# A change to a kernel

A Trainium2 kernel in raw Bass. Each change is traced through the code before it is run; then its result is given, and at the end why.

## The inputs

From the reference program:

~~~python
kernel_name = 'mk_conv_preact_d4_conv_nchw1024_r4_d78267'
~~~

The reference program's inputs, by name, type and shape:

~~~text
x: float32 [8, 256, 32, 32]
L0_conv_in_proj_w: float32 [768, 256]
L0_conv_in_proj_b: float32 [768]
L0_conv_dw_w: float32 [256, 1, 3]
L0_conv_dw_b: float32 [256]
L0_conv_dbc_w: float32 [34, 256]
L0_conv_dbc_b: float32 [34]
L0_conv_A_log: float32 [2, 8]
L0_conv_Dparam: float32 [2]
L0_conv_mobius: float32 [2, 4]
L0_conv_out_proj_w: float32 [256, 256]
L0_conv_out_proj_b: float32 [256]
L1_conv_gate_w: float32 [8, 256]
L1_conv_w1: float32 [8, 256, 256]
L1_conv_w2: float32 [8, 256, 256]
L1_conv_w3: float32 [8, 256, 256]
L2_conv_ow1: float32 [512, 256, 3, 3]
L2_conv_ob1: float32 [512]
L2_conv_w1: float32 [64, 256, 1, 1]
L2_conv_g1: float32 [64]
L2_conv_b1: float32 [64]
L2_conv_m1: float32 [64]
L2_conv_v1: float32 [64]
L2_conv_ow2: float32 [128, 64, 3, 3]
L2_conv_ob2: float32 [128]
L2_conv_w2: float32 [64, 64, 3, 3]
L2_conv_g2: float32 [64]
L2_conv_b2: float32 [64]
L2_conv_m2: float32 [64]
L2_conv_v2: float32 [64]
L2_conv_ow3: float32 [128, 64, 3, 3]
L2_conv_ob3: float32 [128]
L2_conv_w3: float32 [256, 64, 1, 1]
L2_conv_g3: float32 [256]
L2_conv_b3: float32 [256]
L2_conv_m3: float32 [256]
L2_conv_v3: float32 [256]
L3_conv_weights: float32 [256, 64]
~~~

## The kernel

This version passes the check below. Parts that the changes do not touch are left out, as marked.

~~~python
from contextlib import ExitStack
import concourse.bass as bass
from concourse import mybir
F32 = mybir.dt.float32
BF16 = mybir.dt.bfloat16
F32R = mybir.dt.float32r
ALU = mybir.AluOpType
ACT = mybir.ActivationFunctionType
AX = mybir.AxisListType.X
P = 128
B = 8
C = 256
KC = C // P
SIDE = 32
N = SIDE * SIDE
NT = N // P
HALF = 512
NH = N // HALF
PAD = SIDE + 2
HEADS = 2
S = 8
ROWS = 3 * S
DBC = 1 + 2 * S
E = 8
CM = 64
BLK = 32
# ... lines 27 to 32 stand in the diff
    def __init__(self, nc, ctx, tag):
        self.nc, self.ctx, self.tag, self.sems = nc, ctx, tag, {}
    def sb(self, name, shape, dt=F32):
        return self.ctx.enter_context(self.nc.sbuf_tensor(f"{self.tag}_{name}", shape, dt))
    def sem(self, name):
        if name not in self.sems:
            self.sems[name] = self.ctx.enter_context(self.nc.semaphore(f"{self.tag}_{name}"))
        return self.sems[name]
    def clear(self):
        for s in self.sems.values():
            self.nc.gpsimd.sem_clear(s)
        self.nc.all_engine_barrier()
class Chain:
    def __init__(self, eng, sem):
        self.eng, self.sem, self.n = eng, sem, 0
    def __call__(self, ins):
# ... lines 49 to 55 stand in the diff
        link(ins)
# ... lines 57 to 81 stand in the diff
    return nc.vector.tensor_scalar(out, x, moments[:, k, 3:4], moments[:, k, 7:8], ALU.subtract, ALU.mult)
def split_vector(nc, link, parts, full, rest):
    link(nc.vector.tensor_copy(parts[0], full))
    link(nc.vector.tensor_tensor(rest, full, parts[0], ALU.subtract))
    link(nc.vector.tensor_copy(parts[1], rest))
    return nc.vector.tensor_tensor(parts[2], rest, parts[1], ALU.subtract)
def image(ap, b):
    return ap[bass.ds(b, 1), :, :].rearrange("a (k p) n -> (a p) k n", p=P)
def build_scan_layer(nc, t, ps, xcur):
    with ExitStack() as ctx:
        st = Stage(nc, ctx, "l0")
        sem = st.sem
# ... lines 94 to 96 left out
        average = st.sb("average", [P, P])
        ident = st.sb("ident", [P, P])
        minus_half = st.sb("minus_half", [P, 4])
# ... lines 100 to 109 left out
        with ExitStack() as own:
# ... lines 111 to 124 left out
            loaded, chain = so.sem("loaded"), so.sem("chain")
            loads = [
# ... lines 127 to 130 left out
            cols = [(zx, "col_x"), (zy, "col_y"), (token, "col_token")]
# ... lines 132 to 145 left out
            with nc.Block() as block:
                n_loads = len(loads) + len(cols) + len(rest)
                @block.sync
                def _(sp):
                    for dst, src in loads:
                        sp.dma_start(dst[:, 0:src.shape[-1]], src).then_inc(loaded, 16)
                    for dst, name in cols:
                        sp.dma_start(dst[:, N:N + NT], t[name]).then_inc(loaded, 16)
                    for dst, src in rest:
                        sp.dma_start(dst, src).then_inc(loaded, 16)
                    sp.wait_ge(loaded, 16 * n_loads)
                @block.scalar
                def _(act):
                    act.wait_ge(loaded, 16 * n_loads)
                    nc.scalar.activation(decay[:, :, :], decay[:, :, :], ACT.Exp).then_inc(so.sem("decay_exp"), 1)
                @block.gpsimd
                def _(pool):
                    nc.gpsimd.memset(minus_half[:, :], -0.5).then_inc(so.sem("const"), 1)
                    nc.gpsimd.memset(ones[:, :], 1.0).then_inc(so.sem("const"), 1)
                    nc.gpsimd.memset(sc[:, :, 5], 0.5).then_inc(so.sem("const"), 1)
                    pool.wait_ge(so.sem("const"), 3)
                    pool.wait_ge(so.sem("det"), 1)
                    nc.gpsimd.tensor_tensor(sc[:, :, 4], sc[:, :, 4], sc[:, :, 5], ALU.pow).then_inc(so.sem("root"), 1)
                @block.vector
                def _(dve):
                    link = Chain(dve, chain)
                    tt, ts, stt = nc.vector.tensor_tensor, nc.vector.tensor_scalar, nc.vector.scalar_tensor_tensor
                    dve.wait_ge(so.sem("const"), 3)
                    dve.wait_ge(loaded, 16 * n_loads)
# ... lines 175 to 230 left out
                def _(pe):
                    pe.wait_ge(so.sem("const"), 3)
                    for h in range(HEADS):
                        pe.wait_ge(so.sem("diag_ready"), h + 1)
                        for c_ in range(NT):
                            ins = nc.tensor.matmul(ps[:, c_ * P:(c_ + 1) * P], ones[:, :], diag[:, c_, :],
                                                   start=True, stop=True)
                        ins.then_inc(so.sem("ranks_used"), 1)
# ... lines 239 to 241 left out
        stats = st.sb("stats", [P, KC, 6 * NH])
        moments = st.sb("moments", [P, KC, 8])
# ... lines 244 to 249 left out
        rows = st.sb("rows", [P, NT, HEADS, ROWS])
# ... lines 251 to 260 left out
        with nc.Fori(0, B) as b:
            with nc.Block() as block:
                @block.sync
                def _(sp):
                    sp.dma_start(x[:, :, :], image(t["x"], b)).then_inc(sem("x_loaded"), 16)
                    sp.wait_ge(sem("new_x"), KC)
                    sp.dma_start(image(xcur, b), x[:, :, :]).then_inc(sem("stored"), 16)
                    sp.wait_ge(sem("stored"), 16)
# ... lines 269 to 283 left out
                def _(act):
                    link = Chain(act, sem("act_chain"))
                    parts = [ssm[:, 0, 1:N + 1], ssm[:, 1, 1:N + 1], res[:, 0, :], res[:, 1, :], gate[:, 0, :], gate[:, 1, :]]
                    for m in range(6):
                        act.wait_ge(sem("projected"), m + 1)
                        lo = (m % 2) * N
                        nc.scalar.activation(parts[m], ps[:, lo:lo + N], ACT.Silu,
                                             bias=in_b[:, m:m + 1]).then_inc(sem("part_ready"), 1)
                        if m in (2, 3):
                            k = m - 2
                            act.wait_ge(sem("conv_ready"), k + 1)
                            nc.scalar.activation(xf[:, k, :], xf[:, k, :], ACT.Silu,
                                                 bias=dw_b[:, k:k + 1]).then_inc(sem("xf_ready"), 1)
# ... lines 297 to 304 left out
                    nc.scalar.activation(rows[:, :, :, 0:S], rows[:, :, :, 0:S], ACT.Exp).then_inc(sem("decay_ready"), 1)
# ... lines 306 to 317 left out
                    for m in range(KC):
                        act.wait_ge(sem("out_projected"), m + 1)
                        lo = m * N
                        nc.scalar.activation(xf[:, m, :], ps[:, lo:lo + N], ACT.Silu,
                                             bias=out_b[:, m:m + 1]).then_inc(sem("out_ready"), 1)
                @block.vector
                def _(dve):
                    link = Chain(dve, sem("dve_chain"))
                    tt, ts, stt = nc.vector.tensor_tensor, nc.vector.tensor_scalar, nc.vector.scalar_tensor_tensor
                    dve.wait_ge(sem("x_loaded"), 16)
                    norm_stats_vector(nc, dve, st, link, x, stats, moments, ps[:, 7 * HALF:8 * HALF])
                    for k in range(KC):
                        normalise(nc, xn[:, k, :], x[:, k, :], moments, k).then_inc(sem("xn_ready"), 1)
# ... lines 331 to 336 left out
                            ALU.add).then_inc(sem("conv_ready"), 1)
# ... lines 338 to 408 left out
                    pe.wait_ge(sem("xn_ready"), KC)
# ... lines 410 to 494 left out
def build_expert_layer(nc, t, ps, src, dst):
    with ExitStack() as ctx:
        st = Stage(nc, ctx, "l1")
        sem = st.sem
# ... lines 499 to 503 left out
        average = st.sb("average", [P, P])
        ident = st.sb("ident", [P, P], BF16)
        minus_half = st.sb("minus_half", [P, 4])
# ... lines 507 to 509 left out
        stats = st.sb("stats", [P, KC, 6 * NH])
        moments = st.sb("moments", [P, KC, 8])
# ... lines 512 to 523 left out
        loads = [
# ... lines 525 to 531 left out
        with nc.Block() as block:
            @block.sync
            def _(sp):
                for to, of in loads:
                    sp.dma_start(to, of).then_inc(sem("loaded"), 16)
                sp.wait_ge(sem("loaded"), 16 * len(loads))
            @block.gpsimd
            def _(pool):
                nc.gpsimd.memset(minus_half[:, :], -0.5).then_inc(sem("const"), 1)
                pool.wait_ge(sem("const"), 1)
        st.clear()
        steps = [(j, e, f) for j in range(NH) for e in range(E) for f in range(KC)]
        with nc.Fori(0, B) as b:
            with nc.Block() as block:
                @block.sync
                def _(sp):
                    sp.dma_start(x[:, :, :], image(src, b)).then_inc(sem("x_loaded"), 16)
                    sp.wait_ge(sem("new_x"), NH * KC)
                    sp.dma_start(image(dst, b), x[:, :, :]).then_inc(sem("stored"), 16)
                    sp.wait_ge(sem("stored"), 16)
                @block.gpsimd
                def _(pool):
                    norm_stats_pool(nc, pool, st, moments, minus_half)
                @block.scalar
                def _(act):
                    act.wait_ge(sem("shifted"), 1)
                    nc.scalar.activation(prob[:, :, :], prob[:, :, :], ACT.Exp).then_inc(sem("exped"), 1)
                    act.wait_ge(sem("comb_turned"), 1)
                    nc.scalar.activation(comb_t[:, :], ps[0:3 * E, 0:N], ACT.Copy).then_inc(sem("comb_t_ready"), 1)
                    for i, (j, e, f) in enumerate(steps):
                        act.wait_ge(sem("up_ready"), i + 1)
                        if i >= 2:
                            act.wait_ge(sem("hid_ready"), i - 1)
                        nc.scalar.activation(act1[:, i % 2, :], ps[:, (i % 2) * HALF:(i % 2 + 1) * HALF],
                                             ACT.Gelu).then_inc(sem("gelu_ready"), 1)
                @block.vector
                def _(dve):
                    link = Chain(dve, sem("dve_chain"))
# ... lines 570 to 572 left out
                    dve.wait_ge(sem("x_loaded"), 16)
                    norm_stats_vector(nc, dve, st, link, x, stats, moments, ps[:, 7 * HALF:8 * HALF])
                    for k in range(KC):
                        normalise(nc, xn[:, k, :], x[:, k, :], moments, k).then_inc(sem("xn_ready"), 1)
# ... lines 577 to 579 left out
                    tt(prob[:, :, :], logits, spread(best[:, :, 0]), ALU.subtract).then_inc(sem("shifted"), 1)
# ... lines 581 to 617 left out
                def _(pe):
                    norm_stats_tensor(nc, pe, st, moments, average, ps[:, 7 * HALF:8 * HALF])
                    pe.wait_ge(sem("xn_ready"), KC)
# ... lines 621 to 663 left out
            st.clear()
class Coordinates:
# ... lines 666 to 668 left out
    def vector(self, nc, link, i, off, bias, grid):
        stt, ts = nc.vector.scalar_tensor_tensor, nc.vector.tensor_scalar
        high, low = (self.parts2[:, i % 2, j, :] for j in range(2))
        link(stt(self.pos[:, :], off, bias, grid, ALU.add, ALU.add))
        link(ts(self.pos[:, :], self.pos[:, :], 0.0, float(SIDE - 1), ALU.max, ALU.min))
        link(nc.vector.tensor_copy(high, self.pos[:, :]))
        return nc.vector.tensor_tensor(low, self.pos[:, :], high.bitcast(F32), ALU.subtract)
    def stored(self, q, i):
        return self.parts2[q * BLK:(q + 1) * BLK, i % 2, :, :].bitcast(F32)
def padded_rows(pad, j, tap):
# ... lines 679 to 746 stand in the diff
                        lo = (i % 2) * N
                        col = 2 * k + y
                        co.vector(nc, link, i, ps[:, lo:lo + N], ob[:, col:col + 1], grid[:, y, :])\
                          .then_inc(sem("coords_ready"), 1)
# ... lines 751 to 767 stand in the diff
    with ExitStack() as ctx:
        st = Stage(nc, ctx, tag)
        sem = st.sem
        spread_f = st.sb("spread_f", [P, NG, P])
        spread = st.sb("spread", [P, NG, P], F32R)
        fold = st.sb("fold", [P, NG, BLK])
        index = st.sb("index", [P, 1])
        coord = st.sb("coord", [P, SETS, UNITS, N], F32R)
# ... lines 776 to 780 left out
        loads = [(spread_f[:, :, :], t["sel_spread"]), (fold[:, :, :], t["sel_fold"]), (index[:, :], t["minus_index"])]
        with nc.Block() as block:
            @block.sync
            def _(sp):
                for dst, src in loads:
                    sp.dma_start(dst, src).then_inc(sem("loaded"), 16)
            @block.vector
            def _(dve):
                dve.wait_ge(sem("loaded"), 16 * len(loads))
                nc.vector.tensor_copy(spread[:, :, :], spread_f[:, :, :]).then_inc(sem("spread_const"), 1)
                dve.wait_ge(sem("spread_const"), 1)
            @block.gpsimd
            def _(pool):
                nc.gpsimd.memset(img[:, :, :, :], 0.0).then_inc(sem("const"), 1)
                pool.wait_ge(sem("const"), 1)
# ... lines 796 to 799 left out
        with nc.Fori(0, blocks // (SETS * UNITS)) as turn:
            n0 = turn * (SETS * UNITS)
            with nc.Block() as block:
                @block.sync
                def _(sp):
                    for s in range(SETS):
                        sp.dma_start(coord[:, s, :, :].bitcast(F32), coords[bass.ds(n0 + s * UNITS, UNITS), :, :, :, :]
                                     .rearrange("a y s p n -> (y s p) a n")).then_inc(sem(f"coord_loaded{s}"), 16)
                        src = dense[bass.ds((n0 + s * UNITS) * BLK, UNITS * BLK), :]\
                            .rearrange("(g c) (i j) -> c i g j", c=4, j=SIDE)
                        for c in range(4):
                            sp.dma_start(img[c * SIDE:(c + 1) * SIDE, s, :, c * SIDE:(c + 1) * SIDE],
                                         src[c]).then_inc(sem(f"img_loaded{s}"), 16)
                    for r in range(SETS * NH):
                        s, j = divmod(r, NH)
                        sp.wait_ge(sem("res_ready"), r + 1)
                        sp.dma_start(gathered[bass.ds((n0 + s * UNITS) * BLK, P), j * HALF:(j + 1) * HALF],
                                     res[:, r % 2, :]).then_inc(sem(f"stored{r}"), 16)
                    for r in range(SETS * NH):
                        sp.wait_ge(sem(f"stored{r}"), 16)
                @block.scalar
                def _(act):
                    def evacuate(r):
                        act.wait_ge(sem("folded"), NG * (r + 1))
                        if r >= 2:
                            act.wait_ge(sem(f"stored{r - 2}"), 16)
                        nc.scalar.activation(res[:, r % 2, :], ps[:, (6 + r % 2) * HALF:(7 + r % 2) * HALF],
                                             ACT.Copy).then_inc(sem("res_ready"), 1)
                    for i in range(n):
                        act.wait_ge(sem("spread_ready"), i + 1)
# ... lines 830 to 832 left out
                        nc.scalar.activation(wts[:, i % WB, :, :].rearrange("p y n -> p (y n)"), ps[:, lo:lo + 2 * HALF],
                                             ACT.Abs, bias=index[:, 0:1]).then_inc(sem("distance_ready"), 1)
# ... lines 835 to 853 left out
                def _(pe):
                    def spread_step(i):
# ... lines 856 to 865 left out
                        ins.then_inc(sem("spread_ready"), 1)
                    def rows_step(i):
                        s, j, g, u = steps[i]
                        if i % (per * NH) == 0:
                            pe.wait_ge(sem(f"img_loaded{s}"), 64)
                        pe.wait_ge(sem("weights_ready"), i + 1)
                        if i >= 2:
                            pe.wait_ge(sem("weighted"), i - 1)
                        lo = (4 + i % 2) * HALF
                        nc.tensor.matmul(ps[:, lo:lo + HALF], img[:, s, u * NG + g, :], wts[:, i % WB, 0, :], start=True,
                                         stop=True).then_inc(sem("rows_summed"), 1)
                    def fold_steps(q):
                        r, g = divmod(q, NG)
                        pe.wait_ge(sem("weighted"), UNITS * (q + 1))
                        if g == 0 and r >= 2:
                            pe.wait_ge(sem("res_ready"), r - 1)
                        lo = (6 + r % 2) * HALF
                        for u in range(UNITS):
                            ins = nc.tensor.matmul(ps[u * BLK:(u + 1) * BLK, lo:lo + HALF], fold[:, g, :],
                                                   prod[:, (UNITS * q + u) % PB, :], start=(g == 0), stop=(g == NG - 1))
                        ins.then_inc(sem("folded"), 1)
# ... lines 887 to 895 stand in the diff
            st.clear()
def batch_norm_setup(nc, dve, link, sem, cols, out, minus_half):
    link(nc.vector.tensor_scalar(out[:, 2], cols[:, 3], BN_EPS, None, ALU.add))
    nc.vector.tensor_scalar(out[:, 2], out[:, 2], 1.0, None, ALU.mult).then_inc(sem("bn_var"), 1)
    dve.wait_ge(sem("bn_root"), 1)
# ... lines 901 to 925 stand in the diff
            @block.sync
# ... lines 927 to 994 stand in the diff
        st = Stage(nc, ctx, "l3")
        sem = st.sem
        w3 = st.sb("w3", [CM, C])
        wide = st.sb("wide", [P, KC, C])
        cols = st.sb("cols", [P, 4, KC])
        bn = st.sb("bn", [P, 4, KC])
        average = st.sb("average", [P, P])
        minus_half = st.sb("minus_half", [P, 4])
        x = st.sb("x", [P, KC, N])
        xn = st.sb("xn", [P, KC, N])
        stats = st.sb("stats", [P, KC, 6 * NH])
        moments = st.sb("moments", [P, KC, 8])
        h = st.sb("h", [CM, N])
        r = st.sb("r", [P, KC, N])
        loads = [
            (w3[:, :], t["w_4"]), (wide[:, :, :], t["wide"].rearrange("(k p) o -> p k o", p=P)),
            (cols[:, :, :], t["bn3"]), (average[:, :], t["average"]),
        ]
        with nc.Block() as block:
            @block.sync
            def _(sp):
                for dst, src in loads:
                    sp.dma_start(dst, src).then_inc(sem("loaded"), 16)
                sp.wait_ge(sem("loaded"), 16 * len(loads))
            @block.gpsimd
            def _(pool):
                nc.gpsimd.memset(minus_half[:, :], -0.5).then_inc(sem("const"), 1)
                pool.wait_ge(sem("const"), 1)
                pool.wait_ge(sem("bn_var"), 1)
                nc.gpsimd.tensor_tensor(bn[:, 3], bn[:, 2], minus_half[:, 0:KC], ALU.pow).then_inc(sem("bn_root"), 1)
            @block.vector
            def _(dve):
                dve.wait_ge(sem("loaded"), 16 * len(loads))
                link = Chain(dve, sem("dve_chain"))
                batch_norm_setup(nc, dve, link, sem, cols, bn, minus_half)
        st.clear()
        with nc.Fori(0, B) as b:
            with nc.Block() as block:
                @block.sync
                def _(sp):
                    sp.dma_start(h[:, :], gathered[bass.ds(b * CM, CM), :]).then_inc(sem("h_loaded"), 16)
                    sp.dma_start(x[:, :, :], image(xcur, b)).then_inc(sem("x_loaded"), 16)
                    sp.wait_ge(sem("new_x"), KC)
                    sp.dma_start(image(out, b), x[:, :, :]).then_inc(sem("stored"), 16)
                    sp.wait_ge(sem("stored"), 16)
                @block.gpsimd
                def _(pool):
                    norm_stats_pool(nc, pool, st, moments, minus_half)
                @block.scalar
                def _(act):
                    for m in range(KC):
                        act.wait_ge(sem("wide_ready"), m + 1)
                        nc.scalar.activation(r[:, m, :], ps[:, m * N:(m + 1) * N], ACT.Relu, bias=bn[:, 1, m:m + 1],
                                             scale=bn[:, 0, m:m + 1]).then_inc(sem("relu_ready"), 1)
                @block.vector
                def _(dve):
                    link = Chain(dve, sem("dve_chain"))
                    tt = nc.vector.tensor_tensor
                    dve.wait_ge(sem("x_loaded"), 16)
# ... lines 1054 to 1057 left out
                    for k in range(KC):
                        normalise(nc, xn[:, k, :], x[:, k, :], moments, k).then_inc(sem("xn_ready"), 1)
# ... lines 1060 to 1063 left out
                def _(pe):
# ... lines 1065 to 1072 left out
                    pe.wait_ge(sem("xn_ready"), KC)
# ... lines 1074 to 1081 left out
LAYERS = "0123"
def kernel_program(nc, t, out):
    with ExitStack() as ctx:
        def dram(name, shape, dt=F32):
            return nc.dram_tensor(name, shape, dt, kind="Internal").ap()
        ps = ctx.enter_context(nc.psum_tensor("ps", [P, 8 * HALF], F32))
        xcur = dram("xcur", (B, C, N))
# ... lines 1089 to 1092 left out
        dense = dram("dense", (B * C, N))
        gathered = dram("gathered", (B * C, N))
        coords = dram("coords", (B * C // BLK, 2, 2, BLK, N))
        src = t["x"] if LAYERS == "23" else xcur
# ... lines 1097 to 1106 left out
def constants():
# ... lines 1108 to 1127 left out
    return {
# ... lines 1129 to 1134 left out
        "below": (p[None, :] < p[:, None]).astype(np.float32),
        "average": (p[None, :] // 8 == p[:, None] // 8).astype(np.float32) / 8,
        "ident": np.eye(P, dtype=np.float32),
        "sel_rows": ones_bf16(sel_rows),
    }
def kernel(**inputs):
    import numpy as np
    import concourse.bacc as bacc
    from concourse import mybir as _mybir
    from concourse.bass_utils import run_bass_kernel_spmd as _run
    nc = bacc.Bacc("TRN2", target_bir_lowering=False, num_devices=1)
    a = {k: np.asarray(v) for k, v in inputs.items()}
    sent = {
        "x": a["x"].reshape(B, C, N),
        "in_w": a["L0_conv_in_proj_w"].T, "out_w": a["L0_conv_out_proj_w"].T, "dbc_w": a["L0_conv_dbc_w"].T,
    }
    for name, key in (("in_b", "L0_conv_in_proj_b"), ("out_b", "L0_conv_out_proj_b"), ("dw_b", "L0_conv_dw_b")):
# ... lines 1152 to 1167 stand in the diff
        sent[f"bn{n}"] = v if n < 3 else v.reshape(KC, P, 4).transpose(1, 2, 0)
    lw = a["L3_conv_weights"]
    wide = np.zeros((C, C), lw.dtype)
    o, u = np.arange(C)[:, None], np.arange(lw.shape[1])[None, :]
    wide[(o * 32 + u) % C, np.broadcast_to(o, lw.shape)] = lw
    sent["wide"] = wide
    sent.update(constants())
    arrays, t = {}, {}
    for name, v in sent.items():
        v = np.ascontiguousarray(v)
        arrays[f"in_{name}"] = v
        t[name] = nc.dram_tensor(f"in_{name}", v.shape, _mybir.dt.from_np(v.dtype), kind="ExternalInput").ap()
    out = nc.dram_tensor("out_0", (B, C, N), F32, kind="ExternalOutput").ap()
    kernel_program(nc, t, out)
    r = _run(nc, [arrays], core_ids=[0])
    return np.asarray(r.results[0]["out_0"]).reshape(B, C, SIDE, SIDE)
~~~

## The check

Each version is built for the chip and then run in the instruction-level simulator with its race detector on. The run must end, and the outputs must be finite and agree with the reference within bounds. A version can fail by a data race, a semaphore race, a deadlock, NaN or inf, wrong values, a read of memory that it has not written, or a refusal by the build. The simulator fills memory that was never written with NaN and refuses most reads of bytes that still belong to an earlier tile.

## Change 1, to the kernel above

~~~diff
--- before.py
+++ after.py
@@ -27,6 +27,8 @@
 NG = BLK // 4
 UNITS = P // BLK
 SETS = 2
+IMGS = 2
+PASS = 4
 GN_EPS = 1e-5
 BN_EPS = 1e-5
 class Stage:
@@ -49,7 +51,7 @@
         self.n += 1
         ins.then_inc(self.sem, 1)
         self.eng.wait_ge(self.sem, self.n)
-def norm_stats_vector(nc, dve, st, link, x, stats, moments, psum):
+def norm_stats_vector(nc, dve, st, link, x, stats, moments, psum, m=0):
     for k in range(KC):
         for h in range(NH):
             ins = nc.vector.bn_stats(stats[:, k, 6 * h:6 * h + 6], x[:, k, h * HALF:(h + 1) * HALF])
@@ -57,25 +59,25 @@
     for k in range(KC):
         link(nc.vector.bn_aggr(moments[:, k, 0:2], stats[:, k, :]))
     nc.vector.tensor_copy(moments[:, 0:KC, 2], moments[:, 0:KC, 0]).then_inc(st.sem("means_ready"), 1)
-    dve.wait_ge(st.sem("group_means"), 1)
+    dve.wait_ge(st.sem("group_means"), m + 1)
     link(nc.vector.tensor_copy(moments[:, 0:KC, 3], psum[:, 0:KC]))
     link(nc.vector.tensor_tensor(moments[:, 0:KC, 4], moments[:, 0:KC, 0], moments[:, 0:KC, 3], ALU.subtract))
     link(nc.vector.tensor_tensor(moments[:, 0:KC, 4], moments[:, 0:KC, 4], moments[:, 0:KC, 4], ALU.mult))
     nc.vector.tensor_tensor(moments[:, 0:KC, 5], moments[:, 0:KC, 4], moments[:, 0:KC, 1],
                             ALU.add).then_inc(st.sem("spread_ready"), 1)
-    dve.wait_ge(st.sem("group_vars"), 1)
+    dve.wait_ge(st.sem("group_vars"), m + 1)
     nc.vector.tensor_scalar(moments[:, 0:KC, 6], psum[:, 8:8 + KC], GN_EPS, None,
                             ALU.add).then_inc(st.sem("var_eps"), 1)
-    dve.wait_ge(st.sem("rstd"), 1)
-def norm_stats_tensor(nc, pe, st, moments, average, psum):
-    pe.wait_ge(st.sem("means_ready"), 1)
+    dve.wait_ge(st.sem("rstd"), m + 1)
+def norm_stats_tensor(nc, pe, st, moments, average, psum, m=0):
+    pe.wait_ge(st.sem("means_ready"), m + 1)
     nc.tensor.matmul(psum[:, 0:KC], average[:, :], moments[:, 0:KC, 2], start=True,
                      stop=True).then_inc(st.sem("group_means"), 1)
-    pe.wait_ge(st.sem("spread_ready"), 1)
+    pe.wait_ge(st.sem("spread_ready"), m + 1)
     nc.tensor.matmul(psum[:, 8:8 + KC], average[:, :], moments[:, 0:KC, 5], start=True,
                      stop=True).then_inc(st.sem("group_vars"), 1)
-def norm_stats_pool(nc, pool, st, moments, minus_half):
-    pool.wait_ge(st.sem("var_eps"), 1)
+def norm_stats_pool(nc, pool, st, moments, minus_half, m=0):
+    pool.wait_ge(st.sem("var_eps"), m + 1)
     nc.gpsimd.tensor_tensor(moments[:, 0:KC, 7], moments[:, 0:KC, 6], minus_half[:, 0:KC],
                             ALU.pow).then_inc(st.sem("rstd"), 1)
 def normalise(nc, out, x, moments, k):
@@ -679,68 +681,86 @@
     dy, dx = divmod(tap, 3)
     rows = HALF // SIDE
     return pad[:, j * rows + dy:j * rows + dy + rows, dx:dx + SIDE]
+def split_pair(nc, link, high, low, full):
+    link(nc.vector.tensor_copy(high, full))
+    return nc.vector.tensor_tensor(low, full, high.bitcast(F32), ALU.subtract)
+PRODUCTS = ((0, 0), (0, 1), (1, 0))
 def build_offsets_1(nc, t, ps, xcur, dense, coords):
     with ExitStack() as ctx:
         st = Stage(nc, ctx, "o1")
         sem = st.sem
-        ow = st.sb("ow", [P, KC, 9, 2, C])
+        ow = st.sb("ow", [P, 2, KC, 9, 2, C], F32R)
         ob = st.sb("ob", [P, 2 * KC])
         grid = st.sb("grid", [P, 2, N])
         average = st.sb("average", [P, P])
         minus_half = st.sb("minus_half", [P, 4])
-        x = st.sb("x", [P, KC, N])
-        pad = st.sb("pad", [P, KC, PAD, PAD])
+        pad = st.sb("pad", [P, IMGS, 2, KC, PAD, PAD], F32R)
+        with ExitStack() as own:
+            staged = own.enter_context(nc.sbuf_tensor("ow_staged", [P, KC, 9, 2, C], F32))
+            ow_src = t["ow1"].rearrange("(k p) a y c -> p k a y c", p=P)
+            loads = [
+                (staged[:, 0], ow_src[:, 0]), (staged[:, 1], ow_src[:, 1]), (ob[:, :], t["ob1"]),
+                (grid[:, 0, :], t["row_of"].partition_broadcast(P)), (grid[:, 1, :], t["col_of"].partition_broadcast(P)),
+                (average[:, :], t["average"]),
+            ]
+            with nc.Block() as block:
+                @block.sync
+                def _(sp):
+                    for dst, src in loads:
+                        sp.dma_start(dst, src).then_inc(sem("loaded"), 16)
+                @block.vector
+                def _(dve):
+                    link = Chain(dve, sem("dve_chain"))
+                    dve.wait_ge(sem("loaded"), 16 * len(loads))
+                    link(split_pair(nc, link, ow[:, 0], ow[:, 1], staged[:, :, :, :, :]))
+                @block.gpsimd
+                def _(pool):
+                    nc.gpsimd.memset(minus_half[:, :], -0.5).then_inc(sem("const"), 1)
+                    nc.gpsimd.memset(pad[:, :, :, :, :, :].bitcast(F32), 0.0).then_inc(sem("const"), 1)
+                    pool.wait_ge(sem("const"), 2)
+            st.clear()
+        x = st.sb("x", [P, IMGS, KC, N])
         stats = st.sb("stats", [P, KC, 6 * NH])
         moments = st.sb("moments", [P, KC, 8])
         co = Coordinates(st, P)
-        loads = [
-            (ow[:, :, :, :, :], t["ow1"].rearrange("(k p) a y c -> p k a y c", p=P)), (ob[:, :], t["ob1"]),
-            (grid[:, 0, :], t["row_of"].partition_broadcast(P)), (grid[:, 1, :], t["col_of"].partition_broadcast(P)),
-            (average[:, :], t["average"]),
-        ]
-        with nc.Block() as block:
-            @block.sync
-            def _(sp):
-                for dst, src in loads:
-                    sp.dma_start(dst, src).then_inc(sem("loaded"), 16)
-                sp.wait_ge(sem("loaded"), 16 * len(loads))
-            @block.gpsimd
-            def _(pool):
-                nc.gpsimd.memset(minus_half[:, :], -0.5).then_inc(sem("const"), 1)
-                nc.gpsimd.memset(pad[:, :, :, :], 0.0).then_inc(sem("const"), 1)
-                pool.wait_ge(sem("const"), 2)
-        st.clear()
-        kinds = [(k, y) for k in range(KC) for y in range(2)]
-        with nc.Fori(0, B) as b:
+        kinds = [(m, k, y) for m in range(IMGS) for k in range(KC) for y in range(2)]
+        with nc.Fori(0, B // IMGS) as turn:
+            b0 = turn * IMGS
             with nc.Block() as block:
                 @block.sync
                 def _(sp):
-                    sp.dma_start(x[:, :, :], image(xcur, b)).then_inc(sem("x_loaded"), 16)
-                    sp.wait_ge(sem("xn_ready"), KC)
-                    for k in range(KC):
-                        sp.dma_start(dense[bass.ds(b * C + k * P, P), :].rearrange("p (y w) -> p y w", w=SIDE),
-                                     pad[:, k, 1:SIDE + 1, 1:SIDE + 1]).then_inc(sem("stored"), 16)
-                    for i, (k, y) in enumerate(kinds):
+                    for m in range(IMGS):
+                        sp.dma_start(x[:, m], image(xcur, b0 + m)).then_inc(sem(f"x_loaded{m}"), 16)
+                    for m in range(IMGS):
+                        sp.wait_ge(sem("xn_ready"), KC * (m + 1))
+                        sp.dma_start(dense[bass.ds((b0 + m) * C, C), :].rearrange("(k p) n -> p k n", p=P),
+                                     x[:, m]).then_inc(sem("stored"), 16)
+                    for i, (m, k, y) in enumerate(kinds):
                         sp.wait_ge(sem("coords_ready"), i + 1)
                         for q in range(P // BLK):
-                            blk = b * (C // BLK) + k * (P // BLK) + q
+                            blk = (b0 + m) * (C // BLK) + k * (P // BLK) + q
                             sp.dma_start(coords[bass.ds(blk, 1), y, :, :, :].rearrange("a s p n -> (a p) s n"),
                                          co.stored(q, i)).then_inc(sem(f"coords_stored{i}"), 16)
                     for i in range(len(kinds)):
                         sp.wait_ge(sem(f"coords_stored{i}"), 16 * (P // BLK))
-                    sp.wait_ge(sem("stored"), 16 * KC)
+                    sp.wait_ge(sem("stored"), 16 * IMGS)
                 @block.gpsimd
                 def _(pool):
-                    norm_stats_pool(nc, pool, st, moments, minus_half)
+                    for m in range(IMGS):
+                        norm_stats_pool(nc, pool, st, moments, minus_half, m)
                 @block.vector
                 def _(dve):
                     link = Chain(dve, sem("dve_chain"))
-                    dve.wait_ge(sem("x_loaded"), 16)
-                    norm_stats_vector(nc, dve, st, link, x, stats, moments, ps[:, 7 * HALF:8 * HALF])
-                    for k in range(KC):
-                        normalise(nc, pad[:, k, 1:SIDE + 1, 1:SIDE + 1], x[:, k, :].rearrange("p (y w) -> p y w", w=SIDE),
-                                  moments, k).then_inc(sem("xn_ready"), 1)
-                    for i, (k, y) in enumerate(kinds):
+                    for m in range(IMGS):
+                        dve.wait_ge(sem(f"x_loaded{m}"), 16)
+                        norm_stats_vector(nc, dve, st, link, x[:, m], stats, moments, ps[:, 7 * HALF:8 * HALF], m)
+                        for k in range(KC):
+                            normalise(nc, x[:, m, k, :], x[:, m, k, :], moments, k).then_inc(sem("xn_ready"), 1)
+                            dve.wait_ge(sem("xn_ready"), m * KC + k + 1)
+                            inner = [pad[:, m, i, k, 1:SIDE + 1, 1:SIDE + 1] for i in range(2)]
+                            split_pair(nc, link, inner[0], inner[1], x[:, m, k, :].rearrange("p (y w) -> p y w", w=SIDE))\
+                                .then_inc(sem("split_ready"), 1)
+                    for i, (m, k, y) in enumerate(kinds):
                         dve.wait_ge(sem("offsets_ready"), i + 1)
                         if i >= 2:
                             dve.wait_ge(sem(f"coords_stored{i - 2}"), 16 * (P // BLK))
@@ -751,17 +771,20 @@
                         dve.wait_ge(sem("coords_ready"), i + 1)
                 @block.tensor
                 def _(pe):
-                    norm_stats_tensor(nc, pe, st, moments, average, ps[:, 7 * HALF:8 * HALF])
-                    pe.wait_ge(sem("xn_ready"), KC)
-                    for i, (k, y) in enumerate(kinds):
+                    for i, (m, k, y) in enumerate(kinds):
+                        if k == 0 and y == 0:
+                            norm_stats_tensor(nc, pe, st, moments, average, ps[:, 7 * HALF:8 * HALF], m)
+                            pe.wait_ge(sem("split_ready"), KC * (m + 1))
                         if i >= 2:
                             pe.wait_ge(sem("coords_ready"), i - 1)
                         for j in range(NH):
                             lo = (i % 2) * N + j * HALF
                             for n in range(KC * 9):
                                 kk, tap = divmod(n, 9)
-                                ins = nc.tensor.matmul(ps[:, lo:lo + HALF], ow[:, kk, tap, y, k * P:(k + 1) * P],
-                                                       padded_rows(pad[:, kk], j, tap), start=(n == 0), stop=(n == KC * 9 - 1))
+                                for r, (a, c) in enumerate(PRODUCTS):
+                                    ins = nc.tensor.matmul(ps[:, lo:lo + HALF], ow[:, a, kk, tap, y, k * P:(k + 1) * P],
+                                                           padded_rows(pad[:, m, c, kk], j, tap), start=(n == 0 and r == 0),
+                                                           stop=(n == KC * 9 - 1 and r == 2))
                         ins.then_inc(sem("offsets_ready"), 1)
             st.clear()
 def build_gather(nc, t, ps, dense, coords, gathered, blocks, tag):
@@ -887,9 +910,9 @@
                     spread_step(0)
                     spread_step(1)
                     for i in range(n):
-                        rows_step(i)
                         if i + 2 < n:
                             spread_step(i + 2)
+                        rows_step(i)
                         if i % UNITS == 1 and i > UNITS:
                             fold_steps(i // UNITS - 1)
                     fold_steps(n // UNITS - 1)
@@ -901,25 +924,38 @@
     link(nc.vector.tensor_tensor(out[:, 0], cols[:, 0], out[:, 3], ALU.mult))
     link(nc.vector.tensor_tensor(out[:, 1], cols[:, 2], out[:, 0], ALU.mult))
     link(nc.vector.tensor_tensor(out[:, 1], cols[:, 1], out[:, 1], ALU.subtract))
+def stacked_taps():
+    return [(dx, 0, P) for dx in range(3)] + [(dx, 2, CM) for dx in range(3)]
+def stacked_conv(nc, weights, stack, out, concurrent):
+    for i, (dx, dy, rows) in enumerate(stacked_taps()):
+        for j in range(NH):
+            if rows == P or concurrent:
+                base, lift = 0, 0
+            else:
+                base, lift = j * CM, j
+            y0 = j * (HALF // SIDE) + dy - lift
+            ins = nc.tensor.matmul(out[j], weights[base:base + rows, i, :],
+                                   stack[base:base + rows, y0:y0 + HALF // SIDE, dx:dx + SIDE],
+                                   start=(i == 0), stop=(i == 5), skip_group_check=True)
+    return ins
 def build_middle(nc, t, ps, gathered, dense, coords, n):
-    taps = 1 if n == 2 else 9
-    kc, kp = (KC, P) if n == 2 else (1, CM)
     with ExitStack() as ctx:
         st = Stage(nc, ctx, f"o{n}")
         sem = st.sem
-        w = st.sb("w", [kp, kc, taps, CM])
-        ow = st.sb("ow", [CM, 9, P])
+        w = st.sb("w", [P, KC, CM] if n == 2 else [P, 6, CM])
+        ow = st.sb("ow", [P, 6, P])
         ob = st.sb("ob", [P, 1])
-        cols = st.sb("cols", [CM, 4])
-        bn = st.sb("bn", [CM, 4])
+        cols = st.sb("cols", [P, 4])
+        bn = st.sb("bn", [P, 4])
         grid = st.sb("grid", [P, N])
-        minus_half = st.sb("minus_half", [CM, 1])
-        x = st.sb("x", [kp, kc, PAD, PAD])
-        pad = st.sb("pad", [CM, PAD, PAD])
+        minus_half = st.sb("minus_half", [P, 1])
+        x = st.sb("x", [P, PASS, KC, N] if n == 2 else [P, PASS, PAD, PAD])
+        stack = st.sb("stack", [P, PASS, PAD, PAD])
         co = Coordinates(st, P)
         loads = [
-            (w[:, :, :, :], t[f"w_{n}"].rearrange("(k p) a c -> p k a c", p=kp)), (ow[:, :, :], t[f"ow{n}"]),
-            (ob[:, :], t[f"ob{n}"]), (cols[:, :], t[f"bn{n - 1}"]),
+            (w[:, :, :], t[f"w_{n}"].rearrange("(k p) c -> p k c", p=P) if n == 2 else t["w_3"]),
+            (ow[:, :, :], t[f"ow{n}"]), (ob[:, :], t[f"ob{n}"]),
+            (cols[0:CM, :], t[f"bn{n - 1}"]), (cols[CM:P, :], t[f"bn{n - 1}"]),
             (grid[0:CM, :], t["row_of"].partition_broadcast(CM)), (grid[CM:P, :], t["col_of"].partition_broadcast(CM)),
         ]
         with nc.Block() as block:
@@ -927,68 +963,101 @@
             def _(sp):
                 for dst, src in loads:
                     sp.dma_start(dst, src).then_inc(sem("loaded"), 16)
-                sp.wait_ge(sem("loaded"), 16 * len(loads))
             @block.gpsimd
             def _(pool):
                 nc.gpsimd.memset(minus_half[:, :], -0.5).then_inc(sem("const"), 1)
-                nc.gpsimd.memset(pad[:, :, :], 0.0).then_inc(sem("const"), 1)
-                nc.gpsimd.memset(x[:, :, :, :], 0.0).then_inc(sem("const"), 1)
-                pool.wait_ge(sem("const"), 3)
+                nc.gpsimd.memset(stack[:, :, :, :], 0.0).then_inc(sem("const"), 1)
+                if n == 3:
+                    nc.gpsimd.memset(x[:, :, :, :], 0.0).then_inc(sem("const"), 1)
+                pool.wait_ge(sem("const"), n)
                 pool.wait_ge(sem("bn_var"), 1)
                 nc.gpsimd.tensor_tensor(bn[:, 3:4], bn[:, 2:3], minus_half[:, :], ALU.pow).then_inc(sem("bn_root"), 1)
             @block.vector
             def _(dve):
                 dve.wait_ge(sem("loaded"), 16 * len(loads))
                 link = Chain(dve, sem("dve_chain"))
-                batch_norm_setup(nc, dve, link, sem, [cols[:, i:i + 1] for i in range(4)] and cols[:, :].unsqueeze(2),
-                                 bn[:, :].unsqueeze(2), minus_half)
+                batch_norm_setup(nc, dve, link, sem, cols[:, :].unsqueeze(2), bn[:, :].unsqueeze(2), minus_half)
         st.clear()
-        with nc.Fori(0, B) as b:
+        rows = HALF // SIDE
+        with nc.Fori(0, B // PASS) as turn:
+            b0 = turn * PASS
             with nc.Block() as block:
                 @block.sync
                 def _(sp):
-                    for k in range(kc):
-                        sp.dma_start(x[:, k, 1:SIDE + 1, 1:SIDE + 1], gathered[bass.ds(b * (kc * kp) + k * kp, kp), :]
-                                     .rearrange("p (y w) -> p y w", w=SIDE)).then_inc(sem("x_loaded"), 16)
-                    sp.wait_ge(sem("h_ready"), NH)
-                    sp.dma_start(dense[bass.ds(b * CM, CM), :].rearrange("p (y w) -> p y w", w=SIDE),
-                                 pad[:, 1:SIDE + 1, 1:SIDE + 1]).then_inc(sem("stored"), 16)
-                    sp.wait_ge(sem("coords_ready"), 1)
-                    for q in range(P // BLK):
-                        y, half = divmod(q, 2)
-                        sp.dma_start(coords[bass.ds(b * 2 + half, 1), y, :, :, :].rearrange("a s p n -> (a p) s n"),
-                                     co.stored(q, 0)).then_inc(sem("coords_stored"), 16)
-                    sp.wait_ge(sem("coords_stored"), 16 * (P // BLK))
-                    sp.wait_ge(sem("stored"), 16)
+                    for m in range(PASS):
+                        b = b0 + m
+                        if n == 2:
+                            sp.dma_start(x[:, m], gathered[bass.ds(b * C, C), :].rearrange("(k p) n -> p k n", p=P))\
+                              .then_inc(sem(f"x_loaded{m}"), 16)
+                        else:
+                            src = gathered[bass.ds(b * CM, CM), :].rearrange("p (y w) -> p y w", w=SIDE)
+                            for r in range(2):
+                                sp.dma_start(x[r * CM:(r + 1) * CM, m, 1 - r:SIDE + 1 - r, 1:SIDE + 1], src)\
+                                  .then_inc(sem(f"x_loaded{m}"), 16)
+                    for m in range(PASS):
+                        b = b0 + m
+                        sp.wait_ge(sem("h_ready"), 4 * (m + 1))
+                        sp.dma_start(dense[bass.ds(b * CM, CM), :].rearrange("p (y w) -> p y w", w=SIDE),
+                                     stack[0:CM, m, 1:SIDE + 1, 1:SIDE + 1]).then_inc(sem("stored"), 16)
+                        sp.wait_ge(sem("coords_ready"), m + 1)
+                        for q in range(P // BLK):
+                            y, half = divmod(q, 2)
+                            sp.dma_start(coords[bass.ds(b * 2 + half, 1), y, :, :, :].rearrange("a s p n -> (a p) s n"),
+                                         co.stored(q, m)).then_inc(sem(f"coords_stored{m}"), 16)
+                    for m in range(PASS):
+                        sp.wait_ge(sem(f"coords_stored{m}"), 16 * (P // BLK))
+                    sp.wait_ge(sem("stored"), 16 * PASS)
                 @block.scalar
                 def _(act):
-                    for j in range(NH):
-                        act.wait_ge(sem("conv_ready"), j + 1)
-                        nc.scalar.activation(padded_rows(pad, j, 4), ps[0:CM, j * HALF:(j + 1) * HALF]
-                                             .rearrange("p (y w) -> p y w", w=SIDE), ACT.Identity, bias=bn[:, 1:2],
-                                             scale=bn[:, 0:1]).then_inc(sem("h_ready"), 1)
+                    for m in range(PASS):
+                        act.wait_ge(sem("conv_ready"), m + 1)
+                        lo = (m % 2) * HALF
+                        for j in range(NH):
+                            for r in range(2):
+                                part = slice(j * CM, (j + 1) * CM)
+                                y0 = j * rows + 1 - r
+                                nc.scalar.activation(stack[r * CM:(r + 1) * CM, m, y0:y0 + rows, 1:SIDE + 1],
+                                                     ps[part, lo:lo + HALF].rearrange("p (y w) -> p y w", w=SIDE),
+                                                     ACT.Identity, bias=bn[part, 1:2],
+                                                     scale=bn[part, 0:1]).then_inc(sem("h_ready"), 1)
                 @block.vector
                 def _(dve):
                     link = Chain(dve, sem("dve_chain"))
-                    dve.wait_ge(sem("offsets_ready"), 1)
-                    co.vector(nc, link, 0, ps[:, 2 * HALF:4 * HALF], ob[:, 0:1], grid[:, :]).then_inc(sem("coords_ready"), 1)
+                    for m in range(PASS):
+                        dve.wait_ge(sem("offsets_ready"), m + 1)
+                        if m >= 2:
+                            dve.wait_ge(sem(f"coords_stored{m - 2}"), 16 * (P // BLK))
+                        lo = (4 + 2 * (m % 2)) * HALF
+                        co.vector(nc, link, m, ps[:, lo:lo + N], ob[:, 0:1], grid[:, :]).then_inc(sem("coords_ready"), 1)
+                        dve.wait_ge(sem("coords_ready"), m + 1)
                 @block.tensor
                 def _(pe):
-                    pe.wait_ge(sem("x_loaded"), 16 * kc)
-                    for j in range(NH):
-                        for i in range(kc * taps):
-                            k, tap = divmod(i, taps)
-                            ins = nc.tensor.matmul(ps[0:CM, j * HALF:(j + 1) * HALF], w[:, k, tap, :],
-                                                   padded_rows(x[:, k], j, tap if taps == 9 else 4),
-                                                   start=(i == 0), stop=(i == kc * taps - 1))
+                    def conv(m):
+                        pe.wait_ge(sem(f"x_loaded{m}"), 16 if n == 2 else 32)
+                        if m >= 2:
+                            pe.wait_ge(sem("h_ready"), 4 * (m - 1))
+                        lo = (m % 2) * HALF
+                        halves = [ps[j * CM:(j + 1) * CM, lo:lo + HALF] for j in range(NH)]
+                        if n == 2:
+                            for k in range(KC):
+                                for j in range(NH):
+                                    ins = nc.tensor.matmul(halves[j], w[:, k, :], x[:, m, k, j * HALF:(j + 1) * HALF],
+                                                           start=(k == 0), stop=(k == KC - 1), skip_group_check=True)
+                        else:
+                            ins = stacked_conv(nc, w, x[:, m], halves, True)
                         ins.then_inc(sem("conv_ready"), 1)
-                    pe.wait_ge(sem("h_ready"), NH)
-                    for j in range(NH):
-                        for tap in range(9):
-                            lo = (2 + j) * HALF
-                            ins = nc.tensor.matmul(ps[:, lo:lo + HALF], ow[:, tap, :], padded_rows(pad, j, tap),
-                                                   start=(tap == 0), stop=(tap == 8))
-                    ins.then_inc(sem("offsets_ready"), 1)
+                    def offsets(m):
+                        pe.wait_ge(sem("h_ready"), 4 * (m + 1))
+                        if m >= 2:
+                            pe.wait_ge(sem("coords_ready"), m - 1)
+                        lo = (4 + 2 * (m % 2)) * HALF
+                        halves = [ps[:, lo + j * HALF:lo + (j + 1) * HALF] for j in range(NH)]
+                        stacked_conv(nc, ow, stack[:, m], halves, False).then_inc(sem("offsets_ready"), 1)
+                    conv(0)
+                    for m in range(PASS):
+                        if m + 1 < PASS:
+                            conv(m + 1)
+                        offsets(m)
             st.clear()
 def build_last(nc, t, ps, xcur, gathered, out):
     with ExitStack() as ctx:
@@ -1152,16 +1221,19 @@
         sent[name] = a[key].reshape(-1, P).T
     for name in ("dw_w", "dbc_b", "A_log", "Dparam", "mobius"):
         sent[f"L0_conv_{name}"] = a[f"L0_conv_{name}"]
+    def stacked(w):
+        w = w.reshape(CM, 3, 3, -1)
+        return np.concatenate([np.concatenate([w[:, 0], w[:, 1]], 0), np.concatenate([w[:, 2], w[:, 2]], 0)], 1)
     for name in ("w1", "w2", "w3"):
         sent[name] = a[f"L1_conv_{name}"].transpose(2, 0, 1)
     sent["gate_w"] = a["L1_conv_gate_w"].T
     for n, cin in ((1, C), (2, CM), (3, CM)):
         v = a[f"L2_conv_ow{n}"].reshape(cin, 2, cin, 9).transpose(2, 3, 1, 0)
         o = a[f"L2_conv_ob{n}"].reshape(cin, 2)
-        sent[f"ow{n}"] = v if n == 1 else v.reshape(cin, 9, 2 * cin)
+        sent[f"ow{n}"] = v if n == 1 else stacked(v.reshape(cin, 9, 2 * cin))
         sent[f"ob{n}"] = o.reshape(KC, P, 2).transpose(1, 0, 2).reshape(P, 2 * KC) if n == 1 else o.T.reshape(P, 1)
-    sent["w_2"] = a["L2_conv_w1"].reshape(CM, C, 1).transpose(1, 2, 0)
-    sent["w_3"] = a["L2_conv_w2"].reshape(CM, CM, 9).transpose(1, 2, 0)
+    sent["w_2"] = a["L2_conv_w1"].reshape(CM, C).T
+    sent["w_3"] = stacked(a["L2_conv_w2"].reshape(CM, CM, 9).transpose(1, 2, 0))
     sent["w_4"] = a["L2_conv_w3"].reshape(C, CM).T
     for n in (1, 2, 3):
         v = np.stack([a[f"L2_conv_{k}{n}"] for k in "gbmv"], 1)
~~~

### Trace

1. The diff, hunk by hunk.
 - Constants: `IMGS = 2`, `PASS = 4`.
 - `norm_stats_vector/tensor/pool`: a parameter `m=0`; waits on `group_means`, `group_vars`, `rstd`, `means_ready`, `spread_ready` and `var_eps` move from 1 to `m + 1`.
 - `build_offsets_1`: `ow` and `pad` become F32R high/low pairs, a `staged` buffer lives in an inner stack, `x` holds two images, and the loop has `B // IMGS` = 4 turns. `dense` is stored from `x`. `kinds` has 8 entries. PE does three products per tap in PSUM banks 0-3, with statistics in bank 7.
 - Gather: `spread_step(i + 2)` now comes before `rows_step(i)`.
 - `build_middle`: `stacked_conv`, a `stack` buffer, four images per turn, conv in banks 0-1 on two partition halves, offsets in banks 4-7.
 - Host: `stacked` weights, `w_2`, `w_3`, `ow2`, `ow3`.

2. The helpers with the default `m=0`. Layers 0, 1 and 3 pass no `m`, so every threshold is 1 as before. These calls are unaffected.

3. Space in `build_offsets_1`, per partition. `ow` is 2·2·9·2·256·4 = 73728 bytes, `pad` 2·2·2·34·34·4 = 36992, `grid` 8192, `average` 512. `staged` adds 36864, later replaced by `x` 16384, `Coordinates` about 20 KiB and small tiles. The peak is near 157 KiB, against about 208 KiB usable.

4. Setup of `build_offsets_1`. The sync engine no longer waits on `loaded`. Does `st.clear()` come too early? DVE carries `dve.wait_ge(sem("loaded"), 16 * len(loads))` with 6 loads, 96. The gather setup in the passing code has the same division: sync issues, DVE waits, pool waits on `const`. The split itself is waited through `link`. `pad` is zeroed under `const` = 2, which pool awaits. The five free dimensions of that memset and the four of the `ow` split are contiguous; whether the builder merges them is not printed.

5. F32R legality: `pad` is zeroed through `.bitcast(F32)`; `coord` in the passing gather is F32R filled through the same bitcast. `ow` and the interior of `pad` are written by DVE with an F32R output, as `Coordinates.vector` does for `parts2`. No printed line shows a refusal.

6. The statistics with `m` in the DVE program. For m=0: wait `x_loaded0`, write `means_ready` = 1, wait `group_means` >= 1, `spread_ready` = 1, `group_vars` >= 1, `var_eps` = 1, `rstd` >= 1, then two normalise and split rounds giving `xn_ready` = 2 and `split_ready` = 2. The `for m in range(IMGS)` loop then continues to m=1, before the `for i, (m, k, y) in enumerate(kinds)` loop. At m=1 DVE issues the copy that makes `means_ready` = 2 and stops at `dve.wait_ge(st.sem("group_means"), m + 1)`, that is, >= 2. Who supplies the second increment?

7. The PE program. `kinds` is ordered with `m` outermost: i=0..3 belong to m=0 and i=4 is (1, 0, 0). The statistics matmuls stand under `if k == 0 and y == 0`, so they are issued at i=0 with m=0 and at i=4 with m=1.
 - i=0: `norm_stats_tensor(..., 0)` raises `group_means` and `group_vars` to 1, waits `split_ready` >= 2, then runs 2·18·3 = 108 matmuls; `offsets_ready` = 1.
 - i=1: `offsets_ready` = 2, with no wait on coordinates.
 - i=2: `pe.wait_ge(sem("coords_ready"), i - 1)` needs `coords_ready` >= 1.
 - i=4: only here comes the increment of `group_means` to 2.

8. Can `coords_ready` reach 1 while DVE is at the wait of step 6? Its only increment in this builder is on DVE, `co.vector(...).then_inc(sem("coords_ready"), 1)`, in the loop after the `m` loop. DVE's stream has to pass `group_means` >= 2 first. `group_means` is incremented only in `norm_stats_tensor`, on PE. PE's stream has to pass `coords_ready` >= 1 at i=2 before its second call at i=4. DVE waits for PE's i=4, and PE at i=2 waits for DVE's i=0.

9. Could another engine break the circle? Pool waits for `var_eps` >= 2, which DVE raises only after `group_vars` >= 2. Sync, after storing image 0, waits for `xn_ready` >= 4, which also lies behind DVE. Scalar has no program in this block. Each engine has its own instruction stream and the streams meet only through semaphores, as the Trainium skill's architecture page states. PE's reorder window pulls weight loads ahead, while matmuls stay in program order, so it does not move the statistics matmul over the wait. The cycle is closed in the first turn, whatever the timing.

10. The gather reorder. `spread_step(i + 2)` now precedes `rows_step(i)`. Its own waits (lines 856-865) are left out, so whether it waits for something that follows `rows_step(i)` cannot be read here. This loop is reached only after `build_offsets_1`.

11. `build_middle`, geometry. Stack partitions 64-127 hold padded row y+1 at row y: the ACT write with r=1 starts at `j * rows`, and the x DMA for n=3 at row 0. Tap groups 0-2 pair dy=0 with dy=1; groups 3-5 use dy=2 with 64 rows, and the lower copy subtracts `lift` = 1. The host duplicates `w[:, 2]` on both halves. The sums agree.

12. `build_middle`, PSUM and order. In conv the two outputs sit in different quadrants of one bank, so each start flag clears its own half. In offsets the row tiles at 0 and 64 write different banks. conv(2) waits `h_ready` >= 4, all four reads of image 0. offsets(2) waits `coords_ready` >= 1. PE issues conv(0), conv(1), offsets(0), conv(2), so ACT and DVE are never waiting on something behind their own wait. No fault appears there.

13. Weighing. The only definite fault is the cycle in `build_offsets_1`: DVE at `group_means` >= 2 and PE at `coords_ready` >= 1. It is met on the first turn on every schedule, before gather and `build_middle` code runs. A build refusal over the many-dimensional access patterns is possible but unsupported by a printed line. The forecast is that the run stops in a deadlock.

Verdict before the run: it deadlocks (chance of passing: 3 in 100).

### Result

The version deadlocked.

~~~text
DeadlockException: Deadlock detected!
simulate(): machine quiescent with 53 timeline(s) still parked — deadlock:
  core 0 I-11678: parked on SemWait { wait: SyncWait { sync_type: semaphore, id: 184, ant_name: Some("o1_xn_ready"), wait_mode: sem_ge_imm, wait_value: Some(4), wait_reg: None }, receive_overhead_ns: 0 }
  core 0 I-2619: parked on SemWait { wait: SyncWait { sync_type: semaphore, id: 195, ant_name: Some("o1_var_eps"), wait_mode: sem_ge_imm, wait_value: Some(2), wait_reg: None }, receive_overhead_ns: 35 }
  core 0 I-2668: parked on SemWait { wait: SyncWait { sync_type: semaphore, id: 198, ant_name: Some("o1_group_means"), wait_mode: sem_ge_imm, wait_value: Some(2), wait_reg: None }, receive_overhead_ns: 7 }
[cut]
~~~

## Trying a fix

Steps 6 to 9 found it: DVE parks at `o1_group_means` >= 2, pool at `o1_var_eps` >= 2, sync at `o1_xn_ready` >= 4; PE's entry is cut. The second statistics pair must precede PE's first `coords_ready` wait, so i=1 takes it, keeping the products of i=0 first.

~~~diff
--- before.py
+++ after.py
@@ -773,6 +773,7 @@
                 def _(pe):
                     for i, (m, k, y) in enumerate(kinds):
+                        if i < IMGS:
+                            norm_stats_tensor(nc, pe, st, moments, average, ps[:, 7 * HALF:8 * HALF], i)
                         if k == 0 and y == 0:
-                            norm_stats_tensor(nc, pe, st, moments, average, ps[:, 7 * HALF:8 * HALF], m)
                             pe.wait_ge(sem("split_ready"), KC * (m + 1))
                         if i >= 2:
~~~

At i=1 PE needs only `means_ready` and `spread_ready` at 2, which DVE reaches without offsets. DVE then finishes both images, so `coords_ready` can rise and i=4 finds `split_ready` at 4. Bank 7 is apart from banks 0-3, and the third `split_ready` increment follows PE's first wait through `group_means`. The remaining risk is a fault hidden later, in the gather reorder with its left-out waits or in the stacked convolutions. Chance of passing: 83 in 100.

The patched version passed the check.

The run confirms that the patch cures the deadlock: both pairs of statistics matmuls now come before PE's first wait on `coords_ready`. The second pair need only precede the wait on `coords_ready` at i=2; the patch puts it before the products of i=1, so these wait for image 1's statistics too. The gather reorder and the stacked convolutions passed with the rest but were not tested alone, and the patched version was not run on a chip.

## Why change 1 failed

The rule comes from the code: two in-order streams must not each wait for an increment that stands behind the other's wait. The one-image kernel was safe because `norm_stats_tensor` stood before its `kinds` loop. A chip would hang as well: the Trainium skill's page on debugging hangs names an unsatisfiable set of semaphore waits as a usual cause.

The trace in hindsight. Steps 6 to 8 decided it, and step 9's two waits on Pool and sync hold as well.

Step 3 is false in "The peak is near 157 KiB": 73728 + 36992 + 8192 + 512 + 36864 is 156288 bytes, about 153 KiB. The later layout, with 16384 for `x` and 20480 taken for `Coordinates`, gives the same sum before the small tiles.

Step 4 left dimension merging open and step 13 kept a build refusal possible. The first run reached the simulator, which settles that the build accepted the kernel. Step 10 rested on left-out lines; the patched version keeps that reorder and the changed `build_middle`, and the check passes with both.

To carry over. When a per-image loop is batched and one engine finishes all images' statistics before its main loop, check that the engine answering those statistics issues every answer before its first wait on that main loop's output.
